# Stacking the high and low latent halves on 128 partitions, so that the key and value products use the full contraction depth

A Trainium2 kernel in raw Bass, reviewed for correctness before it was run.

## The reference

~~~python
import numpy as np
import jax
import jax.numpy as jnp
def _softmax(x, axis=-1):
    return jax.nn.softmax(x, axis=axis)
def _gelu(x):
    return jax.nn.gelu(x, approximate=True)
def _silu(x):
    return jax.nn.silu(x)
def _sigmoid(x):
    return jax.nn.sigmoid(x)
def _layernorm(x, axis=-1, eps=1e-05):
    m = jnp.mean(x, axis=axis, keepdims=True)
    v = jnp.var(x, axis=axis, keepdims=True)
    return (x - m) / jnp.sqrt(v + eps)
def _scatter_add(tgt, idx, src, axis=0):
    return tgt.at[idx].add(src)
def _segment_sum(src, seg, n):
    return jax.ops.segment_sum(src, seg, n)
kernel_name = 'mk_prb_d1_jaxref_r8_132ffe'
def setup_inputs(seed: int=0):
    np.random.seed(seed)
    _w = jnp.asarray
    def _L0_attn_setup():
        import jax, jax.numpy as jnp
        import numpy as np
        import math
        N_HEAD = 16
        WINDOW = 64
        SINK = 4
        def _sliding_window_sink_mask(T, window, sink):
            i = jnp.arange(T)[:, None]
            j = jnp.arange(T)[None, :]
            causal_band = (j <= i) & (j >= i - (window - 1))
            sink_cols = (j < sink) & (j <= i)
            return causal_band | sink_cols
        key = jax.random.key(seed)
        ks = jax.random.split(key, 6)
        B, T, C, L = (2, 256, 256, 64)
        s = 0.02
        return {'x': jax.random.normal(ks[0], (B, T, C), jnp.float32), 'Wq': jax.random.normal(ks[1], (C, C), jnp.float32) * s, 'Wkv_down': jax.random.normal(ks[2], (L, C), jnp.float32) * s, 'Wk_up': jax.random.normal(ks[3], (C, L), jnp.float32) * s, 'Wv_up': jax.random.normal(ks[4], (C, L), jnp.float32) * s, 'Wo': jax.random.normal(ks[5], (C, C), jnp.float32) * s}
    _L0_attn_in = _L0_attn_setup()
    def _L0_ffn_setup():
        import jax, jax.numpy as jnp
        import numpy as np
        EPS = 1e-06
        Q_B = 128.0
        def layer_norm(x):
            mean = jnp.mean(x, axis=-1, keepdims=True)
            var = jnp.var(x, axis=-1, keepdims=True)
            return (x - mean) / jnp.sqrt(var + EPS)
        def absmax_quant(x):
            gamma = jnp.max(jnp.abs(x), axis=-1, keepdims=True)
            x_hat = jnp.clip(x * Q_B / gamma, -Q_B + EPS, Q_B - EPS)
            return x_hat * gamma / Q_B
        def ternarize_weights(w):
            gamma = jnp.mean(jnp.abs(w))
            return jnp.sign(jnp.round(w / (gamma + EPS))) * gamma
        def bitlinear(x, w):
            xn = layer_norm(x)
            x_hat = xn + jax.lax.stop_gradient(absmax_quant(xn) - xn)
            w_hat = w + jax.lax.stop_gradient(ternarize_weights(w) - w)
            return jnp.einsum('bsd,od->bso', x_hat, w_hat)
        key = jax.random.key(seed)
        k1, k2, k3 = jax.random.split(key, 3)
        B, S, D = (4, 256, 256)
        x = jax.random.normal(k1, (B, S, D), dtype=jnp.float32)
        w_fc = jax.random.normal(k2, (4 * D, D), dtype=jnp.float32) / np.sqrt(D)
        w_proj = jax.random.normal(k3, (D, 4 * D), dtype=jnp.float32) / np.sqrt(4 * D)
        return {'x': x, 'w_fc': w_fc, 'w_proj': w_proj}
    _L0_ffn_in = _L0_ffn_setup()
    _d = {'L0_attn_x': _L0_attn_in['x'], 'L0_attn_Wq': _L0_attn_in['Wq'], 'L0_attn_Wkv_down': _L0_attn_in['Wkv_down'], 'L0_attn_Wk_up': _L0_attn_in['Wk_up'], 'L0_attn_Wv_up': _L0_attn_in['Wv_up'], 'L0_attn_Wo': _L0_attn_in['Wo'], 'L0_ffn_w_fc': _L0_ffn_in['w_fc'], 'L0_ffn_w_proj': _L0_ffn_in['w_proj']}
    _x0 = _d['L0_attn_x']
    _d['L0_attn_x'] = jax.random.normal(jax.random.fold_in(jax.random.key(seed), 1), (4, 256, 256), dtype=_x0.dtype)
    del _x0
    return _d
def reference(L0_attn_x, L0_attn_Wq, L0_attn_Wkv_down, L0_attn_Wk_up, L0_attn_Wv_up, L0_attn_Wo, L0_ffn_w_fc, L0_ffn_w_proj):
    def _L0_attn_ref(x, Wq, Wkv_down, Wk_up, Wv_up, Wo):
        import jax, jax.numpy as jnp
        import numpy as np
        import math
        N_HEAD = 16
        WINDOW = 64
        SINK = 4
        def _sliding_window_sink_mask(T, window, sink):
            i = jnp.arange(T)[:, None]
            j = jnp.arange(T)[None, :]
            causal_band = (j <= i) & (j >= i - (window - 1))
            sink_cols = (j < sink) & (j <= i)
            return causal_band | sink_cols
        B, T, C = x.shape
        H = N_HEAD
        hd = C // H
        q = (x @ Wq.T).reshape(B, T, H, hd).transpose(0, 2, 1, 3)
        latent = x @ Wkv_down.T
        k = (latent @ Wk_up.T).reshape(B, T, H, hd).transpose(0, 2, 1, 3)
        v = (latent @ Wv_up.T).reshape(B, T, H, hd).transpose(0, 2, 1, 3)
        att = jnp.einsum('bhqd,bhkd->bhqk', q, k) / math.sqrt(hd)
        mask = _sliding_window_sink_mask(T, WINDOW, SINK)
        att = jnp.where(mask[None, None], att, -jnp.inf)
        att = jax.nn.softmax(att, axis=-1)
        y = jnp.einsum('bhqk,bhkd->bhqd', att, v)
        y = y.transpose(0, 2, 1, 3).reshape(B, T, C)
        return y @ Wo.T
    def _L0_ffn_ref(x, w_fc, w_proj):
        import jax, jax.numpy as jnp
        import numpy as np
        EPS = 1e-06
        Q_B = 128.0
        def layer_norm(x):
            mean = jnp.mean(x, axis=-1, keepdims=True)
            var = jnp.var(x, axis=-1, keepdims=True)
            return (x - mean) / jnp.sqrt(var + EPS)
        def absmax_quant(x):
            gamma = jnp.max(jnp.abs(x), axis=-1, keepdims=True)
            x_hat = jnp.clip(x * Q_B / gamma, -Q_B + EPS, Q_B - EPS)
            return x_hat * gamma / Q_B
        def ternarize_weights(w):
            gamma = jnp.mean(jnp.abs(w))
            return jnp.sign(jnp.round(w / (gamma + EPS))) * gamma
        def bitlinear(x, w):
            xn = layer_norm(x)
            x_hat = xn + jax.lax.stop_gradient(absmax_quant(xn) - xn)
            w_hat = w + jax.lax.stop_gradient(ternarize_weights(w) - w)
            return jnp.einsum('bsd,od->bso', x_hat, w_hat)
        h = bitlinear(x, w_fc)
        h = jax.nn.gelu(h, approximate=False)
        return bitlinear(h, w_proj)
    x = L0_attn_x
    xn = _layernorm(x, axis=-1)
    x = x + _L0_attn_ref(xn, L0_attn_Wq, L0_attn_Wkv_down, L0_attn_Wk_up, L0_attn_Wv_up, L0_attn_Wo) + _L0_ffn_ref(xn, L0_ffn_w_fc, L0_ffn_w_proj)
    return x
_drawn_inputs = setup_inputs
def setup_inputs(seed=0):
    import zlib
    import numpy as np
    out = dict(_drawn_inputs(seed))
    spreads = {}
    factors = {'L0_attn_Wq': 8.0,
     'L0_attn_Wkv_down': 8.0,
     'L0_attn_Wk_up': 8.0,
     'L0_attn_Wv_up': 8.0,
     'L0_attn_Wo': 8.0}
    for name, (base, spread) in spreads.items():
        noise = np.random.default_rng([zlib.crc32(name.encode()), seed]).standard_normal(out[name].shape)
        drawn = base * np.exp(spread * noise) if base else spread * noise
        out[name] = jnp.asarray(drawn.astype(out[name].dtype))
    for name, factor in factors.items():
        out[name] = (out[name] * factor).astype(out[name].dtype)
    return out
~~~

## The kernel before

This version passed the check below.

Parts that the change does not touch are left out, as marked.

~~~python
import concourse.bass as bass
from concourse import mybir
from contextlib import ExitStack
B, T, C, L, H, F = 4, 256, 256, 64, 16, 1024
HD = C // H
P = 128
WINDOW, SINK = 64, 4
TT_ = T // P
CC = C // P
FC = F // P
G = 4
NT = H // G
BLK = 64
VW = HD + 1
QB = 128.0
LN_EPS, FFN_EPS = 1e-5, 1e-6
BIAS_ROWS = BLK + 2 * H + SINK
MASKED = -(2.0 ** 100)
NORM = 2.0 ** 8
KV_SCALE = 2.0 ** -6
LEAST = 2.0 ** -32
def layer_kernel(nc, x, wq, wkv, wku, wvu, wo, wfc, wproj, c_idf, c_idh, c_idb, c_mask0, c_mask1,
# ... lines 23 to 25 left out
    ALU = mybir.AluOpType
    ACT = mybir.ActivationFunctionType
    AX = mybir.AxisListType
    ctx = ExitStack()
    with ctx:
        def sb(name, shape, dt):
            return ctx.enter_context(nc.sbuf_tensor(name, shape, dt))
        def sem(name):
            return ctx.enter_context(nc.semaphore(name))
# ... lines 35 to 40 left out
        bias = sb("bias", [BIAS_ROWS, 2 * H + 1, P], bf16)
        mov = sb("mov", [BIAS_ROWS, T], bf16)
        rowlo = sb("rowlo", [P, 1], fp32)
        gmask = sb("gmask", [P, G], fp32)
        vsmask = sb("vsmask", [H * SINK, H], fp32)
        ones = sb("ones", [P, P], fp32)
        neghalf = sb("neghalf", [P, 5], fp32)
        wq_r = sb("wq_r", [P, CC, C], fp32)
        wkv_r = sb("wkv_r", [L, C], fp32)
        wku_r = sb("wku_r", [P, CC, L], fp32)
        wvu_r = sb("wvu_r", [P, CC, L], fp32)
        wo_r = sb("wo_r", [P, CC, C], fp32)
        wfc_r = sb("wfc_r", [P, FC, C], fp32)
        wpr_r = sb("wpr_r", [P, CC, F], fp32)
        wqT = sb("wqT", [P, 2, CC, H, 2, HD], fp16)
        wkvT = sb("wkvT", [P, 2, CC, L], fp16)
        wkT = sb("wkT", [L, 2, H, 2, HD], fp16)
        wvT = sb("wvT", [L, 2, C], fp16)
        woT = sb("woT", [P, 2, CC, C], fp16)
        neg_t = sb("neg_t", [P, 2, FC * C], fp16)
        tern = sb("tern", [P, 2, FC * C], fp16)
        fcT = sb("fcT", [P, CC, F], fp16)
        prT = sb("prT", [P, FC, C], fp16)
        wsum = sb("wsum", [P, 2, FC], fp32)
        gam = sb("gam", [P, 2], fp32)
        thr = sb("thr", [P, 2], fp32)
        nthr = sb("nthr", [P, 2], fp32)
# ... lines 68 to 89 left out
        gxq = sb("gxq", [P, TT_], fp32)
        gxr = sb("gxr", [P, TT_], fp32)
        ga1 = sb("ga1", [P, TT_], fp32)
        a1 = sb("a1", [P, TT_], fp32)
        txs = sb("txs", [P, TT_, C], fp32)
        xhT = sb("xhT", [P, CC, T], fp16)
        xlT = sb("xlT", [P, CC, T], fp16)
        thT = sb("thT", [P, CC, T], fp16)
        tlT = sb("tlT", [P, CC, T], fp16)
        latH = sb("latH", [L, T], fp16)
        latL = sb("latL", [L, T], fp16)
        latSH = sb("latSH", [L, H, SINK], fp16)
        latSL = sb("latSL", [L, H, SINK], fp16)
        qh = sb("qh", [P, NT * T], fp16)
        Q = sb("Q", [P, NT, T], fp16)
        KH = sb("KH", [P, NT, T], fp16)
        KL = sb("KL", [P, NT, T], fp16)
        BDH = sb("BDH", [P, NT, P], fp16)
        BDL = sb("BDL", [P, NT, P], fp16)
        VH = sb("VH", [P, 3, H, VW], fp16)
        VL = sb("VL", [P, 3, H, VW], fp16)
        vs32 = sb("vs32", [H * SINK, H, HD], fp32)
        VSH = sb("VSH", [H * SINK, H, VW], fp16)
        VSL = sb("VSL", [H * SINK, H, VW], fp16)
# ... lines 114 to 118 left out
        EH = sb("EH", [P, G, NT, T], fp16)
        EL = sb("EL", [P, G, NT, T], fp16)
        ES32 = sb("ES32", [H * SINK, T], fp32)
        ESH = sb("ESH", [H * SINK, T], fp16)
        ESL = sb("ESL", [H * SINK, T], fp16)
# ... lines 124 to 139 left out
        gh = sb("gh", [P, TT_], fp32)
        ghr = sb("ghr", [P, TT_], fp32)
        ga2 = sb("ga2", [P, TT_], fp32)
        a2 = sb("a2", [P, TT_], fp32)
        t2h = sb("t2h", [P, TT_, FC, P], fp16)
        t2l = sb("t2l", [P, TT_, FC, P], fp16)
        ring = [ctx.enter_context(nc.psum_tensor(f"ring{i}", [P, 2, 512], fp32)) for i in range(3)]
        aux = ctx.enter_context(nc.psum_tensor("aux", [P, 512], fp32))
        acc = ctx.enter_context(nc.psum_tensor("acc", [P, 512], fp32))
        ps_wq, ps_wku, ps_wvu = ring[0][:, 0, :], ring[0][0:L, 1, 0:C], ring[0][0:L, 1, C:2 * C]
        ps_wkv, ps_wo = ring[1][:, 0, 0:CC * L], ring[1][:, 1, :]
        def stage(name, per):
            return sem(name), per, 0
        primed = []
        def primed_stage(name, per):
            primed.append(sem(name))
            return primed[-1], per, 1
        ld_id = sem("ld_id"); ld_const = sem("ld_const"); ld_wf = sem("ld_wf"); ld_wp = sem("ld_wp")
        ld_w = [sem(f"ld_w{n}") for n in ("q", "kv", "ku", "vu", "o")]
        ld_x = stage("ld_x", 16); ld_res = stage("ld_res", 16); st_out = primed_stage("st_out", 16)
        memsets = sem("memsets")
        N_SET = 8
        N_CONST = 16 * 11
# ... lines 163 to 185 left out
        DF, DB = 7, 10
# ... lines 187 to 200 left out
        USES = (
# ... lines 202 to 209 left out
        NU = len(USES)
        assert NU % 3 == 0
        AT = {(n, i): u for u, (n, i, _) in enumerate(USES)}
        def take(eng, name, i, b, back, front):
            u = AT[(name, i)]
            v, cur = u, True
            while True:
# ... lines 217 to 229 left out
                for st, k in USES[v][2]:
                    if cur:
                        wait(eng, st, b + 1 if is_front else b, k)
                    elif is_front:
                        wait(eng, st, b, k)
# ... lines 235 to 245 left out
            with eng.Fori(0, B - 2) as b:
                body(b, True, True, True)
            body(B - 2, True, True, False)
            body(B - 1, True, False, False)
        block = ctx.enter_context(nc.Block())
        @block.sync
        def _(sp):
            sp.dma_start(idf[:], c_idf).then_inc(ld_id, 16)
            sp.dma_start(xin[:], x_v[0]).then_inc(ld_x[0], 16)
            sp.dma_start(wku_r[:], wku.rearrange("(c p) k -> p c k", p=P)).then_inc(ld_w[2], 16)
            sp.dma_start(wo_r[:], wo.rearrange("(c p) k -> p c k", p=P)).then_inc(ld_w[4], 16)
            sp.dma_start(wfc_r[:], wfc.rearrange("(c p) k -> p c k", p=P)).then_inc(ld_wf, 16)
            sp.dma_start(wpr_r[:], wproj.rearrange("(c p) k -> p c k", p=P)).then_inc(ld_wp, 16)
            for dst, src in ((rowlo, c_rowlo), (gmask, c_gmask), (vsmask, c_vsmask), (idh, c_idh), (VSH, c_vsones),
                             (idb, c_idb), (mask0, c_mask0), (mask1, c_mask1), (msink, c_msink), (mov, c_mov),
                             (bias, c_bias)):
                view = dst[:].bitcast(mybir.dt.uint16) if dst.dtype == bf16 else dst[:]
                sp.dma_start(view, src).then_inc(ld_const, 16)
            def body(b, back, front, rows):
                if back:
                    wait_before(sp, xa_ok, b)
                    sp.dma_start(xres[:], x_v[b]).then_inc(ld_res[0], 16)
                    wait(sp, o_ok, b)
                    sp.dma_start(out_v[b], ob[:]).then_inc(st_out[0], 16)
            schedule(sp, body)
            wait(sp, st_out, B - 1)
        @block.gpsimd
        def _(pool):
            for n, (dst, v) in enumerate(((neghalf, -0.5), (wsq, 0.0), (ones, 1.0), (BDH, 0.0), (BDL, 0.0),
                                          (VH, 1.0), (VL, 0.0), (VSL, 0.0))):
                nc.gpsimd.memset(dst[:], v).then_inc(memsets, 1)
            pool.wait_ge(memsets, N_SET)
            for s in primed:
# ... lines 279 to 284 left out
            def low_half(b, r):
# ... lines 286 to 291 left out
                nc.gpsimd.tensor_tensor(EL[at].rearrange("p g t q -> p g (t q)"), E32[:, r],
                                        EH[at].rearrange("p g t q -> p g (t q)"), ALU.subtract).then_inc(el_ok[0], 1)
            def body(b, back, front, rows):
                f = b + 1
                n = b + 2
# ... lines 297 to 341 left out
                if front:
                    if back:
                        wait(pool, pv, b)
                    wait_apart(pool, vs_ok, f, 1)
                    nc.gpsimd.tensor_copy(VSH[:, :, 0:HD], vs32[:]).then_inc(vs_ok[0], 1)
                    wait(pool, vs_ok, f, 2)
                    nc.gpsimd.tensor_tensor(VSL[:, :, 0:HD], vs32[:], VSH[:, :, 0:HD], ALU.subtract).then_inc(vs_ok[0], 1)
                if back:
                    wait(pool, ffn_ok, b)
# ... lines 351 to 353 left out
                    wait(pool, xa_ok, b)
                    wait(pool, att_ok, b)
                    wait_before(pool, st_out, b)
                    nc.gpsimd.tensor_tensor(ob[:], att[:], xff[:], ALU.add).then_inc(o_ok[0], 1)
            schedule(pool, body)
        @block.scalar
        def _(act):
            act.dma_start(wq_r[:], wq.rearrange("(c p) k -> p c k", p=P)).then_inc(ld_w[0], 16)
            act.dma_start(wkv_r[:], wkv).then_inc(ld_w[1], 16)
            act.dma_start(wvu_r[:], wvu.rearrange("(c p) k -> p c k", p=P)).then_inc(ld_w[3], 16)
            for n, w in enumerate((wq_r, wkv_r, wku_r, wvu_r, wo_r)):
                act.wait_ge(ld_w[n], 16)
                if n == 0:
                    act.wait_ge(memsets, N_SET)
                rows = w.shape[0]
                flat = w[:].rearrange("p a k -> p (a k)") if len(w.shape) == 3 else w[:]
                nc.scalar.activation(junk[0:rows, n, 0:flat.shape[1]], flat, ACT.Square, accum_out=wsq[0:rows, n, 0:1]).then_inc(w_sq, 1)
            wait(act, xn_ok, 0)
            act.dma_start(xin[:], x_v[1]).then_inc(ld_x[0], 16)
            act.wait_ge(scales, 1)
            act.wait_ge(w_tr, 2)
            nc.scalar.activation(wkvT[:, 0], ps_wkv.rearrange("p (c l) -> p c l", c=CC), ACT.Copy, scale=sc[:, 1:2]).then_inc(w_ev, 1)
            for c in range(CC):
                nc.scalar.activation(wqT[:, 0, c, :, :, :], ps_wq[:, c * C:(c + 1) * C].rearrange("p (h e) -> p h e", h=H).unsqueeze(2).to_broadcast([P, H, 2, HD]),
                                     ACT.Copy, scale=sc[:, 0:1]).then_inc(w_ev, 1)
            act.wait_ge(w_tr, 3)
            nc.scalar.activation(woT[:, 0], ps_wo.rearrange("p (c k) -> p c k", c=CC), ACT.Copy, scale=sc[:, 4:5]).then_inc(w_ev, 1)
            def up_weights():
                nc.scalar.activation(wkT[:, 0], ps_wku.rearrange("p (h e) -> p h e", h=H).unsqueeze(2).to_broadcast([L, H, 2, HD]),
                                     ACT.Copy, scale=sc[0:L, 2:3]).then_inc(w_ev, 1)
                nc.scalar.activation(wvT[:, 0], ps_wvu, ACT.Copy, scale=sc[0:L, 3:4]).then_inc(w_ev, 1)
            def body(b, back, front, rows):
                f = b + 1
                def exponentials(r):
                    gp, tp = divmod(r, 2)
                    at = (slice(None), slice(2 * gp, 2 * gp + 2), slice(2 * tp, 2 * tp + 2))
                    src = ring[AT[("p2", r)] % 3]
                    wait(act, s2, b, r + 1)
                    if r == 0:
                        wait_before(act, el_ok, b)
                    nc.scalar.activation(E32[:, r], src[:], ACT.Exp, scale=un[:, 0:1]).then_inc(ex[0], 1)
                    nc.scalar.activation(EH[at].rearrange("p g t q -> p g (t q)"), src[:], ACT.Exp, scale=un[:, 0:1]).then_inc(exh[0], 1)
                if back and rows:
                    wait(act, xn_ok, b + 1)
                    act.dma_start(xin[:], x_v[b + 2]).then_inc(ld_x[0], 16)
                if back:
                    for i in range(TT_):
# ... lines 401 to 404 left out
                        nc.scalar.activation(gl[:, i, :], ring[AT[("fc", i)] % 3][:].rearrange("p a n -> p (a n)"),
                                             ACT.Gelu, scale=a1[:, i:i + 1]).then_inc(gelu[0], 1)
                if front:
                    wait(act, tr_x, f)
                    src = ring[AT[("f_tr", 0)] % 3]
                    if back:
                        wait(act, mm_q, b)
                    nc.scalar.activation(xhT[:], src[:, 0, :].rearrange("p (c t) -> p c t", c=CC), ACT.Copy).then_inc(xh_ok[0], 1)
                    if back:
                        wait(act, fc, b)
                    nc.scalar.activation(thT[:], src[:, 1, :].rearrange("p (c t) -> p c t", c=CC), ACT.Copy).then_inc(th_ok[0], 1)
                    if not back:
                        up_weights()
                if back:
                    wait(act, s2s, b)
                    wait_before(act, pv, b)
                    for e in (ES32, ESH):
                        nc.scalar.activation(e[:], aux[0:H * SINK, 0:T], ACT.Exp, scale=un[0:H * SINK, 0:1]).then_inc(exs[0], 1)
                    for r in range(3):
                        exponentials(r)
                if front:
                    wait(act, mm_lat, f)
                    if back:
                        wait(act, mm_v, b)
                    nc.scalar.activation(latH[:], aux[0:L, 0:T], ACT.Copy).then_inc(lath_ok[0], 1)
                    nc.scalar.activation(latSH[:], aux[0:L, 0:SINK].unsqueeze(1).to_broadcast([L, H, SINK]),
                                         ACT.Copy).then_inc(lath_ok[0], 1)
                    if not back:
                        weights()
                if back:
                    exponentials(3)
                if front:
                    wait(act, mm_q, f)
                    if back:
                        wait(act, q_ok, b)
                    nc.scalar.activation(qh[:], ring[AT[("f_q", 0)] % 3][:].rearrange("p a n -> p (a n)"), ACT.Copy).then_inc(qh_ok[0], 1)
                    wait(act, mm_k, f)
                    if back:
                        wait(act, s2s, b)
                    nc.scalar.activation(KH[:].rearrange("p t n -> p (t n)"), ring[AT[("f_k", 0)] % 3][:].rearrange("p a n -> p (a n)"),
                                         ACT.Copy, scale=KV_SCALE).then_inc(kh_ok[0], 1)
                def hidden_high(i):
                    wait(act, tr_h, b, i + 1)
                    if i == 0:
                        wait_before(act, pr, b)
                    nc.scalar.activation(t2h[:, i].rearrange("p k n -> p (k n)"), hidden_slot(i, front)[:].rearrange("p a n -> p (a n)"),
                                         ACT.Copy).then_inc(t2h_ok[0], 1)
                if back:
                    hidden_high(0)
# ... lines 454 to 459 left out
                if front:
# ... lines 461 to 466 left out
                    nc.scalar.activation(VH[:, :, :, 0:HD], slot[:].rearrange("p a n -> p (a n)")[:, 0:3 * C]
                                         .rearrange("p (j h d) -> p j h d", j=3, h=H), ACT.Copy, scale=KV_SCALE).then_inc(vh_ok[0], 1)
                    if not back:
                        weights_transposed()
                def transposed_high():
                    wait(act, tr_y, b)
                    wait_before(act, mm_wo, b)
                    nc.scalar.activation(yhT[:], aux[:].rearrange("p (c t) -> p c t", c=CC), ACT.Copy).then_inc(yh_ok[0], 1)
                def ffn_scaled(i):
                    wait(act, pr, b, i + 1)
# ... lines 477 to 490 left out
                if back and rows:
# ... lines 492 to 494 left out
                    for i in range(TT_):
                        nc.scalar.activation(txs[:, i, :], cx[:, i, :], ACT.Copy, scale=gxq[:, i:i + 1]).then_inc(tx_ok[0], 1)
                if back and front:
                    wait(act, mm_wo, b)
                    wait_before(act, o_ok, b)
                    nc.scalar.activation(att[:], aux[:].rearrange("p (i c) -> p i c", i=TT_), ACT.Copy, scale=un[:, 1:2]).then_inc(att_ok[0], 1)
            def weights():
                act.wait_ge(undo, 1)
                act.wait_ge(ld_wf, 16)
                for c in range(FC):
                    nc.scalar.activation(tern[:, 0, c * C:(c + 1) * C], wfc_r[:, c, :], ACT.Abs,
                                         accum_out=wsum[:, 0, c:c + 1]).then_inc(w_abs, 1)
            def weights_transposed():
                for c, src in enumerate((acc[:], aux[:])):
                    act.wait_ge(w_tr, 4 + c)
                    nc.scalar.activation(fcT[:, c, :], src.bitcast(fp16), ACT.Copy).then_inc(w_ev, 1)
                for j, src in enumerate((acc[:], aux[:])):
                    act.wait_ge(w_tr, 6 + j)
                    nc.scalar.activation(prT[:, 4 * j:4 * j + 4, :], src.bitcast(fp16).rearrange("p (k c) -> p k c", k=4),
                                         ACT.Copy).then_inc(w_ev, 1)
            schedule(act, body)
        @block.vector
        def _(dve):
            def flat(t):
                return t.rearrange("p a n -> p (a n)")
            pro = [0]
# ... lines 521 to 528 left out
            def scale_factors():
                dve.wait_ge(roots, 1)
                nc.vector.tensor_scalar(sc[:], rsq[:], NORM, None, ALU.mult).then_inc(scales, 1)
                did_pro(nc.vector.tensor_scalar(rr[:, 0:1], root[:, 0:1], root[:, 2:3], 1.0 / (NORM ** 2 * HD ** 0.5), ALU.mult, ALU.mult))
                did_pro(nc.vector.tensor_scalar(rr[:, 1:2], root[:, 4:5], root[:, 3:4], NORM ** -2, ALU.mult, ALU.mult))
                settle_pro()
                nc.vector.tensor_scalar(un[:], rr[:], root[:, 1:2], 1.0 / (NORM * KV_SCALE), ALU.mult, ALU.mult).then_inc(undo, 1)
            def weight_low_halves(up):
                def low(ev, k, lo, src, hi):
                    dve.wait_ge(w_ev, ev)
                    nc.vector.scalar_tensor_tensor(out=lo, in0=src, scalar=sc[0:src.shape[0], k:k + 1], in1=hi,
                                                   op0=ALU.mult, op1=ALU.subtract).then_inc(w_lo, 1)
                if not up:
                    low(1, 1, wkvT[:, 1], ps_wkv.rearrange("p (c l) -> p c l", c=CC), wkvT[:, 0])
                    for c in range(CC):
                        for d in range(2):
                            low(3, 0, wqT[:, 1, c, :, d, :], ps_wq[:, c * C:(c + 1) * C].rearrange("p (h e) -> p h e", h=H), wqT[:, 0, c, :, d, :])
                else:
                    low(4, 4, woT[:, 1], ps_wo.rearrange("p (c k) -> p c k", c=CC), woT[:, 0])
                    for d in range(2):
                        low(6, 2, wkT[:, 1, :, d, :], ps_wku.rearrange("p (h e) -> p h e", h=H), wkT[:, 0, :, d, :])
                    low(6, 3, wvT[:, 1], ps_wvu, wvT[:, 0])
            def weights():
# ... lines 552 to 563 left out
            def ternary(n):
# ... lines 565 to 571 left out
                nc.vector.scalar_tensor_tensor(out=tern[:, n], in0=w, scalar=thr[:, n:n + 1], in1=neg_t[:, n],
                                               op0=ALU.is_gt, op1=ALU.subtract).then_inc(w_tern, 1)
            def body(b, back, front, rows):
                f = b + 1
                steps = {"f": 0, "b": 0}
                def did(ins, w):
                    steps[w] += 1
                    ins.then_inc((dve_f if w == "f" else dve_b)[0], 1)
                def settle(w, how=wait):
                    how(dve, dve_f if w == "f" else dve_b, b + 2 if w == "f" else b, steps[w])
# ... lines 582 to 616 left out
                def row_scale():
                    if back:
                        wait(dve, cx_ok, n)
                    else:
                        for i in range(TT_):
                            nc.vector.tensor_scalar(cx[:, i, :], xn[:, i, :], mv2[:, i, 0:1], None, ALU.subtract).then_inc(cx_ok[0], 1)
                        wait(dve, cx_ok, n)
                    if front:
# ... lines 625 to 636 left out
                if back:
                    wait(dve, mT, b)
                    wait_before(dve, s2s, b)
                    nc.vector.tensor_copy(mov[BLK:BLK + 2 * H, :], aux[BLK:BLK + 2 * H, 0:T // 2].bitcast(bf16)).then_inc(mT_ok[0], 1)
                if not (back or front):
                    row_stats()
# ... lines 643 to 647 left out
                def hidden_centred(i):
                    wait(dve, gelu, b, i + 1)
                    for j in range(2):
                        did(nc.vector.bn_stats(sth[:, i, j, :], gl[:, i, 512 * j:512 * j + 512]), "b")
                    settle("b", wait_apart)
                    did(nc.vector.bn_aggr(mvh[:, i, :], flat(sth[:, i])), "b")
                    settle("b")
                    nc.vector.tensor_scalar(ch[:, i, :], gl[:, i, :], mvh[:, i, 0:1], None, ALU.subtract).then_inc(ch_ok[0], 1)
                def latents_low():
                    wait(dve, mm_lat, f)
                    wait(dve, lath_ok, f)
                    nc.vector.tensor_tensor(latL[:], aux[0:L, 0:T], latH[:], ALU.subtract).then_inc(latl_ok[0], 1)
                    nc.vector.tensor_tensor(latSL[:], aux[0:L, 0:SINK].unsqueeze(1).to_broadcast([L, H, SINK]), latSH[:], ALU.subtract).then_inc(latl_ok[0], 1)
                def hidden_scaled(i):
                    wait(dve, ch_ok, b, i + 1)
                    if i == 0:
                        wait_before(dve, a2_ok, b)
                    nc.vector.tensor_reduce(out=gh[:, i:i + 1], in_=ch[:, i, :], axis=AX.X, op=ALU.max,
                                            apply_absolute_value=True).then_inc(gh_ok[0], 1)
                    wait(dve, gh_ok, b, i + 1)
                    did(nc.vector.reciprocal(ghr[:, i:i + 1], gh[:, i:i + 1]), "b")
                    if i == 1 and front:
# ... lines 670 to 672 left out
                def hidden_low(i):
                    wait(dve, t2h_ok, b, i + 1)
                    nc.vector.tensor_tensor(t2l[:, i].rearrange("p k n -> p (k n)"), hidden_slot(i, front)[:].rearrange("p a n -> p (a n)"),
                                            t2h[:, i].rearrange("p k n -> p (k n)"), ALU.subtract).then_inc(t2l_ok[0], 1)
                if back:
                    hidden_centred(0)
                if front:
                    wait(dve, tr_x, f)
                    src = ring[AT[("f_tr", 0)] % 3]
                    wait(dve, xh_ok, f)
                    nc.vector.tensor_tensor(xlT[:], src[:, 0, :].rearrange("p (c t) -> p c t", c=CC), xhT[:], ALU.subtract).then_inc(xl_ok[0], 1)
                    wait(dve, th_ok, f)
                    nc.vector.tensor_tensor(tlT[:], src[:, 1, :].rearrange("p (c t) -> p c t", c=CC), thT[:], ALU.subtract).then_inc(tl_ok[0], 1)
                if front and not back:
                    weight_low_halves(up=True)
# ... lines 688 to 737 left out
                if front:
# ... lines 739 to 743 left out
                    nc.vector.scalar_tensor_tensor(out=vs32[:], in0=ring[AT[("f_v", 0)] % 3][0:H * SINK, 1, C:2 * C].rearrange("p (h d) -> p h d", h=H), scalar=KV_SCALE,
                                                   in1=vsmask[:].unsqueeze(2).to_broadcast([H * SINK, H, HD]), op0=ALU.mult, op1=ALU.mult).then_inc(vs_ok[0], 1)
                if back:
                    wait(dve, yh_ok, b)
                    wait_before(dve, mm_wo, b)
                    nc.vector.tensor_tensor(ylT[:], aux[:].rearrange("p (c t) -> p c t", c=CC), yhT[:], ALU.subtract).then_inc(yl_ok[0], 1)
                if rows and back:
                    row_scale()
                if front:
# ... lines 753 to 761 left out
                    wait(dve, red1s, f)
                    nc.vector.tensor_tensor(flat(mm), flat(mx), flat(smx), ALU.max).then_inc(mm_ok[0], 1)
                    wait(dve, mm_ok, f)
                    if back:
# ... lines 766 to 768 left out
                    nc.vector.scalar_tensor_tensor(out=mhl[:, :, 1, :], in0=mm[:], scalar=-1.0, in1=mhl[:, :, 0, :],
                                                   op0=ALU.mult, op1=ALU.subtract).then_inc(m_ok[0], 1)
                if back and not front:
                    wait(dve, mm_wo, b)
# ... lines 773 to 780 left out
        def _(pe):
            def flat(t):
                return t.rearrange("p a n -> p (a n)")
            pe.wait_ge(ld_id, 16)
            pe.wait_ge(ld_w[0], 16)
            for c in range(CC):
                for r in range(CC):
                    last = nc.tensor.transpose(ps_wq[:, c * C + r * P:c * C + (r + 1) * P], wq_r[:, r, c * P:(c + 1) * P], idf[:])
            last.then_inc(w_tr, 1)
            pe.wait_ge(ld_w[1], 16)
            for c in range(CC):
                nc.tensor.transpose(ps_wkv[:, c * L:(c + 1) * L], wkv_r[:, c * P:(c + 1) * P], idf[0:L, 0:L])
            for n, (w, dst) in enumerate(((wku_r, ps_wku), (wvu_r, ps_wvu))):
                pe.wait_ge(ld_w[2 + n], 16)
                for r in range(CC):
                    last = nc.tensor.transpose(dst[:, r * P:(r + 1) * P], w[:, r, :], idf[:])
            last.then_inc(w_tr, 1)
            pe.wait_ge(ld_w[4], 16)
            for c in range(CC):
                for r in range(CC):
                    last = nc.tensor.transpose(ps_wo[:, c * C + r * P:c * C + (r + 1) * P], wo_r[:, r, c * P:(c + 1) * P], idf[:])
            last.then_inc(w_tr, 1)
            pe.wait_ge(w_sq, 5)
            nc.tensor.matmul(acc[:, 0:10], ones[:], flat(wsq), start=True, stop=True).then_inc(w_sqtot, 1)
            N_EV, N_LO = 6, 9
            HALVES = ((0, 0), (0, 1), (1, 0))
            def weight_totals():
                pe.wait_ge(w_abs, FC + 1)
                pe.wait_ge(bounds, 1)
                nc.tensor.matmul(acc[:, 0:2 * FC], ones[:], flat(wsum), start=True, stop=True).then_inc(w_tot, 1)
            def first_ternary():
                pe.wait_ge(w_tern, 1)
                pe.wait_ge(means, 1)
                wait(pe, latl_ok, 0)
                for c, dst in enumerate((acc[:], aux[:])):
                    for k in range(FC):
# ... lines 817 to 819 left out
            def second_ternary():
                pe.wait_ge(w_tern, 2)
                for j, dst in enumerate((acc[:], aux[:])):
                    pe.wait_ge(w_ev, N_EV + 1 + j)
                    for k in range(4):
                        for c in range(CC):
# ... lines 826 to 828 left out
            def body(b, back, front, rows):
# ... lines 830 to 875 left out
                    wait(pe, tx_ok, f)
                    for c in range(CC):
                        for i in range(TT_):
                            last = nc.tensor.transpose(s[:, 1, c * T + i * P:c * T + (i + 1) * P], txs[:, i, c * P:(c + 1) * P], idf[:])
                    last.then_inc(tr_x[0], 1)
                def latents():
                    wait(pe, xh_ok, f)
                    wait(pe, xl_ok, f)
                    if not back:
                        pe.wait_ge(w_lo, 1)
                    if back:
                        wait(pe, exs, b)
                    for n, (x_half, w_half) in enumerate(HALVES):
                        for c in range(CC):
                            last = nc.tensor.matmul(aux[0:L, 0:T], wkvT[:, w_half, c, :], (xhT, xlT)[x_half][:, c, :],
                                                    start=(n == 0 and c == 0), stop=(n == 2 and c == CC - 1))
                    last.then_inc(mm_lat[0], 1)
                if back:
                    fc_tile(0)
                    wait(pe, m_ok, b)
                    wait_before(pe, att_ok, b)
                    for i in range(TT_):
                        last = nc.tensor.transpose(aux[BLK:BLK + 2 * H, 0:T // 2].bitcast(bf16)[:, i * P:(i + 1) * P],
                                                   mhl[:, i].rearrange("p a h -> p (a h)"), idb[:])
# ... lines 900 to 928 left out
                        last.then_inc(s2[0], 1)
                        if front and r == 3:
                            latents()
                if front:
                    if not back:
                        transposed_rows()
                        latents()
                def q_products():
                    if not back:
                        pe.wait_ge(w_lo, 6)
                    s = slot("f_q")
                    for t in range(NT):
                        for n, (x_half, w_half) in enumerate(HALVES):
                            for c in range(CC):
                                last = nc.tensor.matmul(s[:, t // 2, (t % 2) * T:(t % 2 + 1) * T],
                                                        wqT[:, w_half, c, G * t:G * t + G].rearrange("p h d e -> p (h d e)"), (xhT, xlT)[x_half][:, c, :],
                                                        start=(n == 0 and c == 0), stop=(n == 2 and c == CC - 1), skip_group_check=True)
                    last.then_inc(mm_q[0], 1)
                def k_products():
                    wait(pe, lath_ok, f)
                    wait(pe, latl_ok, f)
                    if not back:
                        pe.wait_ge(w_lo, N_LO)
                    s = slot("f_k")
                    for t in range(NT):
                        for n, (l_half, w_half) in enumerate(HALVES):
                            last = nc.tensor.matmul(s[:, t // 2, (t % 2) * T:(t % 2 + 1) * T],
                                                    wkT[:, w_half, G * t:G * t + G].rearrange("p h d e -> p (h d e)"), (latH, latL)[l_half][:],
                                                    start=(n == 0), stop=(n == 2), skip_group_check=True)
                    last.then_inc(mm_k[0], 1)
                def hidden_transposed(i):
                    wait(pe, t2, b, i + 1)
                    if front:
                        slot("t2T", i)
                    else:
                        wait(pe, exh, b, 2 + i)
                    s = hidden_slot(i, front)
                    for k in range(FC):
# ... lines 967 to 1000 left out
                if back:
# ... lines 1002 to 1006 left out
                    if front:
                        wait(pe, exh, b)
                        wait(pe, latl_ok, f)
                        values(EH, ESH, ((VH, VSH), (VL, VSL)), True)
                        hidden_transposed(1)
# ... lines 1012 to 1016 left out
                                hidden_transposed(r - 1)
                        second_product(0)
                        second_product(1)
                    wait(pe, els, b)
                    wait(pe, el_ok, b)
                    values(EL, ESL, ((VH, VSH),), False)
                if front:
                    s = slot("f_v")
                    for j in range(3):
                        for n, (l_half, w_half) in enumerate(HALVES):
                            last = nc.tensor.matmul(s[:, j // 2, (j % 2) * C:(j % 2 + 1) * C], (latH, latL)[l_half][:, BLK * j:BLK * j + P],
                                                    wvT[:, w_half], start=(n == 0), stop=(n == 2), skip_group_check=True)
                    for n, (l_half, w_half) in enumerate(HALVES):
                        last = nc.tensor.matmul(s[0:H * SINK, 1, C:2 * C], (latSH, latSL)[l_half][:].rearrange("p h s -> p (h s)"), wvT[:, w_half],
                                                start=(n == 0), stop=(n == 2), skip_group_check=True)
                    last.then_inc(mm_v[0], 1)
                if back:
                    wait(pe, y_ok, b)
                    for c in range(CC):
                        for i in range(TT_):
                            last = nc.tensor.transpose(aux[:, c * T + i * P:c * T + (i + 1) * P], y[:, i, c * P:(c + 1) * P], idf[:])
                    last.then_inc(tr_y[0], 1)
                for i in range(TT_):
                    if back and front:
# ... lines 1041 to 1057 left out
                if front and not back:
                    pe.wait_ge(w_ev, N_EV + 4)
            schedule(pe, body)
def shape_constants():
# ... lines 1062 to 1074 left out
    k["c_msink"] = bf16_bits(np.tile(sink[0:P], (1, H)))
# ... lines 1076 to 1087 left out
    mov[0:BLK] = np.tile(np.eye(BLK), (1, T // BLK))
# ... lines 1089 to 1099 left out
_INS = ["L0_attn_x", "L0_attn_Wq", "L0_attn_Wkv_down", "L0_attn_Wk_up", "L0_attn_Wv_up", "L0_attn_Wo",
        "L0_ffn_w_fc", "L0_ffn_w_proj"]
def kernel(**inputs):
# ... lines 1103 to 1108 left out
    for name, a in {**given, **shape_constants()}.items():
        arrays[f"in_{name}"] = a
        args.append(nc.dram_tensor(f"in_{name}", a.shape, mybir.dt.from_np(a.dtype), kind="ExternalInput").ap())
    args.append(nc.dram_tensor("out_0", (B, T, C), mybir.dt.float32, kind="ExternalOutput").ap())
# ... lines 1113 to 1116 left out
~~~

## The change

The key, value and sink-value products each took three matmuls with a contraction of 64: high by high, high by low and low by high. The change writes the latent twice, on partitions 0–63 and 64–127, keeps the fp16 high part in the lower half and turns the upper half in place into the fp16 remainder. The up-projection weights are duplicated on both partition halves. One 128-row matmul then gives both products with the high weights, and one 64-row matmul adds the low weights. The saving is one matmul in three in `f_k` and `f_v`.

~~~diff
--- before.py
+++ after.py
@@ -46,17 +46,17 @@
         ones = sb("ones", [P, P], fp32)
         neghalf = sb("neghalf", [P, 5], fp32)
         wq_r = sb("wq_r", [P, CC, C], fp32)
         wkv_r = sb("wkv_r", [L, C], fp32)
-        wku_r = sb("wku_r", [P, CC, L], fp32)
-        wvu_r = sb("wvu_r", [P, CC, L], fp32)
+        wku_r = sb("wku_r", [P, CC, 2, L], fp32)
+        wvu_r = sb("wvu_r", [P, CC, 2, L], fp32)
         wo_r = sb("wo_r", [P, CC, C], fp32)
         wfc_r = sb("wfc_r", [P, FC, C], fp32)
         wpr_r = sb("wpr_r", [P, CC, F], fp32)
         wqT = sb("wqT", [P, 2, CC, H, 2, HD], fp16)
-        wkvT = sb("wkvT", [P, 2, CC, L], fp16)
-        wkT = sb("wkT", [L, 2, H, 2, HD], fp16)
-        wvT = sb("wvT", [L, 2, C], fp16)
+        wkvT = sb("wkvT", [P, 2, CC, 2, L], fp16)
+        wkT = sb("wkT", [P, 2, H, 2, HD], fp16)
+        wvT = sb("wvT", [P, 2, C], fp16)
         woT = sb("woT", [P, 2, CC, C], fp16)
         neg_t = sb("neg_t", [P, 2, FC * C], fp16)
         tern = sb("tern", [P, 2, FC * C], fp16)
         fcT = sb("fcT", [P, CC, F], fp16)
@@ -95,12 +95,10 @@
         xhT = sb("xhT", [P, CC, T], fp16)
         xlT = sb("xlT", [P, CC, T], fp16)
         thT = sb("thT", [P, CC, T], fp16)
         tlT = sb("tlT", [P, CC, T], fp16)
-        latH = sb("latH", [L, T], fp16)
-        latL = sb("latL", [L, T], fp16)
-        latSH = sb("latSH", [L, H, SINK], fp16)
-        latSL = sb("latSL", [L, H, SINK], fp16)
+        lat = sb("lat", [P, T], fp16)
+        latS = sb("latS", [P, H, SINK], fp16)
         qh = sb("qh", [P, NT * T], fp16)
         Q = sb("Q", [P, NT, T], fp16)
         KH = sb("KH", [P, NT, T], fp16)
         KL = sb("KL", [P, NT, T], fp16)
@@ -145,9 +143,9 @@
         t2l = sb("t2l", [P, TT_, FC, P], fp16)
         ring = [ctx.enter_context(nc.psum_tensor(f"ring{i}", [P, 2, 512], fp32)) for i in range(3)]
         aux = ctx.enter_context(nc.psum_tensor("aux", [P, 512], fp32))
         acc = ctx.enter_context(nc.psum_tensor("acc", [P, 512], fp32))
-        ps_wq, ps_wku, ps_wvu = ring[0][:, 0, :], ring[0][0:L, 1, 0:C], ring[0][0:L, 1, C:2 * C]
+        ps_wq, ps_wku, ps_wvu = ring[0][:, 0, :], ring[0][:, 1, 0:C], ring[0][:, 1, C:2 * C]
         ps_wkv, ps_wo = ring[1][:, 0, 0:CC * L], ring[1][:, 1, :]
         def stage(name, per):
             return sem(name), per, 0
         primed = []
@@ -251,9 +249,10 @@
         @block.sync
         def _(sp):
             sp.dma_start(idf[:], c_idf).then_inc(ld_id, 16)
             sp.dma_start(xin[:], x_v[0]).then_inc(ld_x[0], 16)
-            sp.dma_start(wku_r[:], wku.rearrange("(c p) k -> p c k", p=P)).then_inc(ld_w[2], 16)
+            for d in range(2):
+                sp.dma_start(wku_r[:, :, d, :], wku.rearrange("(c p) k -> p c k", p=P)).then_inc(ld_w[2], 16)
             sp.dma_start(wo_r[:], wo.rearrange("(c p) k -> p c k", p=P)).then_inc(ld_w[4], 16)
             sp.dma_start(wfc_r[:], wfc.rearrange("(c p) k -> p c k", p=P)).then_inc(ld_wf, 16)
             sp.dma_start(wpr_r[:], wproj.rearrange("(c p) k -> p c k", p=P)).then_inc(ld_wp, 16)
             for dst, src in ((rowlo, c_rowlo), (gmask, c_gmask), (vsmask, c_vsmask), (idh, c_idh), (VSH, c_vsones),
@@ -359,30 +358,31 @@
         @block.scalar
         def _(act):
             act.dma_start(wq_r[:], wq.rearrange("(c p) k -> p c k", p=P)).then_inc(ld_w[0], 16)
             act.dma_start(wkv_r[:], wkv).then_inc(ld_w[1], 16)
-            act.dma_start(wvu_r[:], wvu.rearrange("(c p) k -> p c k", p=P)).then_inc(ld_w[3], 16)
+            for d in range(2):
+                act.dma_start(wvu_r[:, :, d, :], wvu.rearrange("(c p) k -> p c k", p=P)).then_inc(ld_w[3], 16)
             for n, w in enumerate((wq_r, wkv_r, wku_r, wvu_r, wo_r)):
-                act.wait_ge(ld_w[n], 16)
+                act.wait_ge(ld_w[n], 32 if n in (2, 3) else 16)
                 if n == 0:
                     act.wait_ge(memsets, N_SET)
-                rows = w.shape[0]
-                flat = w[:].rearrange("p a k -> p (a k)") if len(w.shape) == 3 else w[:]
-                nc.scalar.activation(junk[0:rows, n, 0:flat.shape[1]], flat, ACT.Square, accum_out=wsq[0:rows, n, 0:1]).then_inc(w_sq, 1)
+                once = w[:, :, 0, :] if len(w.shape) == 4 else w[:] if len(w.shape) == 3 else w[:].unsqueeze(1)
+                rows, a, k = once.shape
+                nc.scalar.activation(junk[0:rows, n, 0:a * k].rearrange("p (a k) -> p a k", a=a), once, ACT.Square, accum_out=wsq[0:rows, n, 0:1]).then_inc(w_sq, 1)
             wait(act, xn_ok, 0)
             act.dma_start(xin[:], x_v[1]).then_inc(ld_x[0], 16)
             act.wait_ge(scales, 1)
             act.wait_ge(w_tr, 2)
-            nc.scalar.activation(wkvT[:, 0], ps_wkv.rearrange("p (c l) -> p c l", c=CC), ACT.Copy, scale=sc[:, 1:2]).then_inc(w_ev, 1)
+            nc.scalar.activation(wkvT[:, 0], ps_wkv.rearrange("p (c l) -> p c l", c=CC).unsqueeze(2).to_broadcast([P, CC, 2, L]), ACT.Copy, scale=sc[:, 1:2]).then_inc(w_ev, 1)
             for c in range(CC):
                 nc.scalar.activation(wqT[:, 0, c, :, :, :], ps_wq[:, c * C:(c + 1) * C].rearrange("p (h e) -> p h e", h=H).unsqueeze(2).to_broadcast([P, H, 2, HD]),
                                      ACT.Copy, scale=sc[:, 0:1]).then_inc(w_ev, 1)
             act.wait_ge(w_tr, 3)
             nc.scalar.activation(woT[:, 0], ps_wo.rearrange("p (c k) -> p c k", c=CC), ACT.Copy, scale=sc[:, 4:5]).then_inc(w_ev, 1)
             def up_weights():
-                nc.scalar.activation(wkT[:, 0], ps_wku.rearrange("p (h e) -> p h e", h=H).unsqueeze(2).to_broadcast([L, H, 2, HD]),
-                                     ACT.Copy, scale=sc[0:L, 2:3]).then_inc(w_ev, 1)
-                nc.scalar.activation(wvT[:, 0], ps_wvu, ACT.Copy, scale=sc[0:L, 3:4]).then_inc(w_ev, 1)
+                nc.scalar.activation(wkT[:, 0], ps_wku.rearrange("p (h e) -> p h e", h=H).unsqueeze(2).to_broadcast([P, H, 2, HD]),
+                                     ACT.Copy, scale=sc[:, 2:3]).then_inc(w_ev, 1)
+                nc.scalar.activation(wvT[:, 0], ps_wvu, ACT.Copy, scale=sc[:, 3:4]).then_inc(w_ev, 1)
             def body(b, back, front, rows):
                 f = b + 1
                 def exponentials(r):
                     gp, tp = divmod(r, 2)
@@ -425,10 +425,10 @@
                 if front:
                     wait(act, mm_lat, f)
                     if back:
                         wait(act, mm_v, b)
-                    nc.scalar.activation(latH[:], aux[0:L, 0:T], ACT.Copy).then_inc(lath_ok[0], 1)
-                    nc.scalar.activation(latSH[:], aux[0:L, 0:SINK].unsqueeze(1).to_broadcast([L, H, SINK]),
+                    nc.scalar.activation(lat[:], aux[:, 0:T], ACT.Copy).then_inc(lath_ok[0], 1)
+                    nc.scalar.activation(latS[:], aux[:, 0:SINK].unsqueeze(1).to_broadcast([P, H, SINK]),
                                          ACT.Copy).then_inc(lath_ok[0], 1)
                     if not back:
                         weights()
                 if back:
@@ -538,9 +538,10 @@
                     dve.wait_ge(w_ev, ev)
                     nc.vector.scalar_tensor_tensor(out=lo, in0=src, scalar=sc[0:src.shape[0], k:k + 1], in1=hi,
                                                    op0=ALU.mult, op1=ALU.subtract).then_inc(w_lo, 1)
                 if not up:
-                    low(1, 1, wkvT[:, 1], ps_wkv.rearrange("p (c l) -> p c l", c=CC), wkvT[:, 0])
+                    for d in range(2):
+                        low(1, 1, wkvT[:, 1, :, d, :], ps_wkv.rearrange("p (c l) -> p c l", c=CC), wkvT[:, 0, :, d, :])
                     for c in range(CC):
                         for d in range(2):
                             low(3, 0, wqT[:, 1, c, :, d, :], ps_wq[:, c * C:(c + 1) * C].rearrange("p (h e) -> p h e", h=H), wqT[:, 0, c, :, d, :])
                 else:
@@ -655,10 +656,10 @@
                     nc.vector.tensor_scalar(ch[:, i, :], gl[:, i, :], mvh[:, i, 0:1], None, ALU.subtract).then_inc(ch_ok[0], 1)
                 def latents_low():
                     wait(dve, mm_lat, f)
                     wait(dve, lath_ok, f)
-                    nc.vector.tensor_tensor(latL[:], aux[0:L, 0:T], latH[:], ALU.subtract).then_inc(latl_ok[0], 1)
-                    nc.vector.tensor_tensor(latSL[:], aux[0:L, 0:SINK].unsqueeze(1).to_broadcast([L, H, SINK]), latSH[:], ALU.subtract).then_inc(latl_ok[0], 1)
+                    nc.vector.tensor_tensor(lat[L:P], aux[L:P, 0:T], lat[L:P], ALU.subtract).then_inc(latl_ok[0], 1)
+                    nc.vector.tensor_tensor(latS[L:P], aux[L:P, 0:SINK].unsqueeze(1).to_broadcast([L, H, SINK]), latS[L:P], ALU.subtract).then_inc(latl_ok[0], 1)
                 def hidden_scaled(i):
                     wait(dve, ch_ok, b, i + 1)
                     if i == 0:
                         wait_before(dve, a2_ok, b)
@@ -790,21 +791,22 @@
             pe.wait_ge(ld_w[1], 16)
             for c in range(CC):
                 nc.tensor.transpose(ps_wkv[:, c * L:(c + 1) * L], wkv_r[:, c * P:(c + 1) * P], idf[0:L, 0:L])
             for n, (w, dst) in enumerate(((wku_r, ps_wku), (wvu_r, ps_wvu))):
-                pe.wait_ge(ld_w[2 + n], 16)
+                pe.wait_ge(ld_w[2 + n], 32)
                 for r in range(CC):
-                    last = nc.tensor.transpose(dst[:, r * P:(r + 1) * P], w[:, r, :], idf[:])
+                    last = nc.tensor.transpose(dst[:, r * P:(r + 1) * P], w[:, r].rearrange("p d l -> p (d l)"), idf[:])
             last.then_inc(w_tr, 1)
             pe.wait_ge(ld_w[4], 16)
             for c in range(CC):
                 for r in range(CC):
                     last = nc.tensor.transpose(ps_wo[:, c * C + r * P:c * C + (r + 1) * P], wo_r[:, r, c * P:(c + 1) * P], idf[:])
             last.then_inc(w_tr, 1)
             pe.wait_ge(w_sq, 5)
             nc.tensor.matmul(acc[:, 0:10], ones[:], flat(wsq), start=True, stop=True).then_inc(w_sqtot, 1)
-            N_EV, N_LO = 6, 9
+            N_EV, N_LO = 6, 10
             HALVES = ((0, 0), (0, 1), (1, 0))
+            STACKED = ((0, P), (1, L))
             def weight_totals():
                 pe.wait_ge(w_abs, FC + 1)
                 pe.wait_ge(bounds, 1)
                 nc.tensor.matmul(acc[:, 0:2 * FC], ones[:], flat(wsum), start=True, stop=True).then_inc(w_tot, 1)
@@ -881,14 +883,14 @@
                 def latents():
                     wait(pe, xh_ok, f)
                     wait(pe, xl_ok, f)
                     if not back:
-                        pe.wait_ge(w_lo, 1)
+                        pe.wait_ge(w_lo, 2)
                     if back:
                         wait(pe, exs, b)
                     for n, (x_half, w_half) in enumerate(HALVES):
                         for c in range(CC):
-                            last = nc.tensor.matmul(aux[0:L, 0:T], wkvT[:, w_half, c, :], (xhT, xlT)[x_half][:, c, :],
+                            last = nc.tensor.matmul(aux[:, 0:T], wkvT[:, w_half, c].rearrange("p d l -> p (d l)"), (xhT, xlT)[x_half][:, c, :],
                                                     start=(n == 0 and c == 0), stop=(n == 2 and c == CC - 1))
                     last.then_inc(mm_lat[0], 1)
                 if back:
                     fc_tile(0)
@@ -934,9 +936,9 @@
                         transposed_rows()
                         latents()
                 def q_products():
                     if not back:
-                        pe.wait_ge(w_lo, 6)
+                        pe.wait_ge(w_lo, 7)
                     s = slot("f_q")
                     for t in range(NT):
                         for n, (x_half, w_half) in enumerate(HALVES):
                             for c in range(CC):
@@ -950,12 +952,12 @@
                     if not back:
                         pe.wait_ge(w_lo, N_LO)
                     s = slot("f_k")
                     for t in range(NT):
-                        for n, (l_half, w_half) in enumerate(HALVES):
+                        for w_half, rows_ in STACKED:
                             last = nc.tensor.matmul(s[:, t // 2, (t % 2) * T:(t % 2 + 1) * T],
-                                                    wkT[:, w_half, G * t:G * t + G].rearrange("p h d e -> p (h d e)"), (latH, latL)[l_half][:],
-                                                    start=(n == 0), stop=(n == 2), skip_group_check=True)
+                                                    wkT[0:rows_, w_half, G * t:G * t + G].rearrange("p h d e -> p (h d e)"), lat[0:rows_],
+                                                    start=(w_half == 0), stop=(w_half == 1), skip_group_check=True)
                     last.then_inc(mm_k[0], 1)
                 def hidden_transposed(i):
                     wait(pe, t2, b, i + 1)
                     if front:
@@ -1022,14 +1024,14 @@
                     values(EL, ESL, ((VH, VSH),), False)
                 if front:
                     s = slot("f_v")
                     for j in range(3):
-                        for n, (l_half, w_half) in enumerate(HALVES):
-                            last = nc.tensor.matmul(s[:, j // 2, (j % 2) * C:(j % 2 + 1) * C], (latH, latL)[l_half][:, BLK * j:BLK * j + P],
-                                                    wvT[:, w_half], start=(n == 0), stop=(n == 2), skip_group_check=True)
-                    for n, (l_half, w_half) in enumerate(HALVES):
-                        last = nc.tensor.matmul(s[0:H * SINK, 1, C:2 * C], (latSH, latSL)[l_half][:].rearrange("p h s -> p (h s)"), wvT[:, w_half],
-                                                start=(n == 0), stop=(n == 2), skip_group_check=True)
+                        for w_half, rows_ in STACKED:
+                            last = nc.tensor.matmul(s[:, j // 2, (j % 2) * C:(j % 2 + 1) * C], lat[0:rows_, BLK * j:BLK * j + P],
+                                                    wvT[0:rows_, w_half], start=(w_half == 0), stop=(w_half == 1), skip_group_check=True)
+                    for w_half, rows_ in STACKED:
+                        last = nc.tensor.matmul(s[0:H * SINK, 1, C:2 * C], latS[0:rows_].rearrange("p h s -> p (h s)"), wvT[0:rows_, w_half],
+                                                start=(w_half == 0), stop=(w_half == 1), skip_group_check=True)
                     last.then_inc(mm_v[0], 1)
                 if back:
                     wait(pe, y_ok, b)
                     for c in range(CC):
~~~

## The check

The check is the build for the chip, then a run in the instruction-level simulator with its race detector on. The run must end, and the outputs must be finite and agree with the reference within bounds. The ways it can end:

A. it passes
B. a data race: two accesses to the same memory (SBUF, PSUM or DRAM) that nothing orders, a PSUM bank conflict among them
C. a semaphore race: a wait that different increments can meet, or an increment or clear that is not ordered with a wait and can change what the wait sees
D. deadlock or hang: instructions wait on each other for ever, whether the build finds the cycle, the simulator stops, or the run times out
E. NaN or inf turns up in an output or on the way
F. wrong values: finite, but they differ from the reference by more than the check allows
G. a read of memory that was never written or still holds another tile's data, or an access out of bounds
H. the build refuses the kernel: no space, an operand or instruction that the hardware rules do not allow, or a check of the builder such as low-precision accumulation
I. the chip stops the program with an error

## The review, before the run

**`aux`, now written on all 128 partitions.** This is the main new hazard. `latents()` used to write `aux[0:L, 0:T]` and now writes `aux[:, 0:T]`. Partitions 64–95 hold the transposed maxima, which DVE copies into `mov`.
- PE runs `latents()` after score block `r == 3`. Those score products consume `mov`, so PE must already have waited on `mT_ok`. That wait is in lines not shown, but the previous version needed it for the same read.
- ACT's read of the sink scores is covered by `wait(pe, exs, b)`.
- Before the next PE write to `aux`, `k_products`, `first_ternary` and the call to `values` with front set all wait on `latl_ok`.
- DVE starts only after `wait(dve, lath_ok, f)`, by which time both ACT reads are done, so the two engines do not meet in the bank.
- The group opens with one `start` over all four quadrants. The earlier users of the bank are finished by then.

**`lat` and `latS`, now written by two engines.**
- ACT writes 128 rows. DVE waits on `lath_ok`, then overwrites rows 64–127 in place.
- PE waits on both semaphores before `f_k`. `f_v` follows in PE order.
- ACT's next write waits on `mm_v`. PE reached that point only after `latl_ok`, so the new ACT-after-DVE write is ordered through PE.
- The first trip has no earlier reader.

**Semaphore counts.**
- `w_lo`: two for `wkvT`, four for `wqT`, one for `woT`, two for `wkT`, one for `wvT`, which makes 10. The waits are 2 (`wkvT` complete), 7 (through `woT`) and `N_LO = 10`. All three match.
- `w_ev` still has 6 increments before the ternary work.
- `ld_w[2]` and `ld_w[3]` get two DMAs of 16 each. ACT and PE both wait for 32, the full total, so no partial completion can satisfy a wait.
- A stale `w_lo` wait before `f_tr` is implausible. `woT` and the up-projection low halves are produced after `tr_x` on DVE, so `f_tr` cannot use `ring[0]` or `ring[1]`.

**Interleaved DMA destinations.** `wku_r[:, :, 0, :]` and `wku_r[:, :, 1, :]` interleave but share no byte. `EH[at]` already has interleaved blocks touched by ACT and Pool at once, and that version passed.

**Layouts.**
- The transpose input `w[:, r]` flattens to `[128, 128]`. Its output row `d*64 + l` gives two copies of the weight.
- `wkvT[:, w_half, c]` flattens `(d l)` in the same order, so `aux` rows `l` and `64 + l` are equal.
- The four-dimensional broadcasts have the same form as the existing `wqT` one.
- `sc` covers 128 partitions, since `wqT` already uses it that way.

**Products.** `STACKED` gives hi·hi plus lo·hi over 128 rows, then hi·lo over 64 rows. These are the same three terms as before. Rows 64–127 of the low weights are written and never used. Both row counts start at partition 0, so no two different row tiles write one bank.

**Uninitialised reads.** Every row of `lat`, `wkT` and `wvT` that PE reads is written first.

**Partition starts.** Both DVE latent operations have every operand at partition 64 and only one PSUM input. That is within the limit of one PSUM tensor input stated in the Trainium skill's page "PSUM — Partial Sum Buffer".

**Space.** Raw weights add 1024 bytes per partition and `wkvT` adds 512, while the latents give back 640. The net is 896 bytes. An estimate of the total, with the hidden tiles guessed, is about 188 KiB against roughly 208 KiB usable.

**Least trust.** The squared-norm activation now passes `once` as a three-dimensional operand together with `accum_out`. Every earlier visible use was flattened to two dimensions. The Trainium skill's page "ScalarE activation tables: per-element evaluation and per-set limits" says the accumulator sums along the free dim. Summing over both free dims into one value per row is the natural reading. Only copy `d = 0` is summed, so the norm is unchanged.

Chances: A 87%, B 4%, C 1%, D 1%, E 1%, F 2%, G 1%, H 3%, I 0%.
Forecast: A.

## The result

The version passed the check.

## An earlier try

An earlier version of this change failed with a data race:

~~~text
PsumBankConflict: PSUM bank conflict (core 0): PE WRITE(ring1) and the earlier DVE READ(ring1) both use PSUM bank 3, partitions 0-31, and nothing orders them: the earlier instruction is DVE instruction #33 and engine PE is only synchronized with DVE instructions through #31. Two engines may not access one 2048-byte PSUM bank within the same 32-partition quadrant at the same time, reads included and whether or not their bytes overlap (here partitions 0-127 on DVE and 0-127 on PE): the bank is one single-ported RAM per partition and the hardware does not arbitrate. On trn2 the NEFF runs to completion and NRT reports TRAINIUM_NC_ERROR_TYPE_PSUM_COLLISION (NRT_EXEC_COMPLETED_WITH_ERR, code 1004), a colliding read can return corrupted data and a colliding Activation or DVE write is mostly dropped; measured for every pairing of a PE write, an Activation read or write and a DVE read or write in one block, clean across quadrants and across banks. Order the two with a semaphore wait, or put them on different banks. (neuron-cc's scheduler fences such pairs, in a pass concourse does not run; Tile serializes the accesses to each PSUM bank.)
[cut]
~~~

From that version to this one:

~~~diff
--- before.py
+++ after.py
@@ -931,19 +931,19 @@
                         last.then_inc(s2[0], 1)
                         if front and r == 3:
                             latents()
                 if front:
                     if not back:
                         transposed_rows()
                         latents()
                 def q_products():
                     if not back:
-                        pe.wait_ge(w_lo, 6)
+                        pe.wait_ge(w_lo, 7)
                     s = slot("f_q")
                     for t in range(NT):
                         for n, (x_half, w_half) in enumerate(HALVES):
                             for c in range(CC):
                                 last = nc.tensor.matmul(s[:, t // 2, (t % 2) * T:(t % 2 + 1) * T],
                                                         wqT[:, w_half, c, G * t:G * t + G].rearrange("p h d e -> p (h d e)"), (xhT, xlT)[x_half][:, c, :],
                                                         start=(n == 0 and c == 0), stop=(n == 2 and c == CC - 1), skip_group_check=True)
                     last.then_inc(mm_q[0], 1)
                 def k_products():
~~~

## Which parts matter

Each of these was run through the same check:

- the change without its part at lines 149 to 370 (from `ps_wq, ps_wku, ps_wvu = ring[0][:, 0, :], ring[0][0:L, 1, 0:C], ring[0`) of the kernel before: was refused by the build ("AssertionError: in_.size() = 16384, out.size() = 32768 in_.shape = (128, 2, 64), out.shape = (128, 2, 2, 64) /   line 1113, in kernel: layer_kernel(nc, *args) /   line 249, in layer_kernel: @block.sync")

## Why

**The threshold in `q_products`.** This place is decided by a run. DVE makes the low halves in code order, and each `low(...)` adds one to `w_lo`. Before the change the running counts were 1 after `wkvT`, 5 after the four `wqT` pieces, 6 after `woT`, 8 after `wkT` and 9 after `wvT`. The new loop `for d in range(2):` around the `wkvT` low half adds one increment, so the counts become 2, 6, 7, 9 and 10.

The first trip's `q_products` reads no `woT`. Its old wait of 6 reached one step past `wqT`, to the DVE instruction that reads `ps_wo`, which is `ring[1][:, 1, :]`. With ring tensors of two banks each, that is bank 3. The wait therefore kept PE from overwriting a bank that DVE was still reading.

The earlier try left this threshold at 6 while the counts had moved, so 6 meant only "`wqT` complete". The tool reported `PE WRITE(ring1) and the earlier DVE READ(ring1) both use PSUM bank 3`. It named DVE instruction #33, with PE synchronized only through #31.

The code order fits. `xlT`, `tlT` and the `woT` low half follow each other on DVE, and PE's last wait shown before `q_products` that reaches past the six increments is `xl_ok`. If #33 is the `woT` low half and waits are not numbered, #31 is `xlT`. Of that try, the part shown differs from the passing version only in `pe.wait_ge(w_lo, 7)`, which restores the order.

**The other two thresholds.** `latents()` waits for 2, so both copies of the low `wkvT` are written before PE reads them. `N_LO` is 10, so both `wkT` pieces and `wvT` are done before `f_k`, and before `f_v` behind it on PE. Left a step short, neither wait would by itself cover the last low half. Other waits may still cover it: `xlT` follows the `wkvT` low halves on DVE, so the wait on `xl_ok` in `latents()` reaches past them, and the wait on `latl_ok` in `k_products` may do the same for `wvT`. Neither slip was run.

**`lat` and `latS` in place.** ACT writes 128 rows. DVE waits on `wait(dve, lath_ok, f)` and then overwrites rows 64–127. PE waits on both `lath_ok` and `latl_ok` in `k_products`, and `f_v` comes later on PE. ACT's next write waits on `mm_v`, which PE raises only after those waits, so it is also ordered after DVE's write. A PE wait on `lath_ok` alone could let PE read rows that DVE is changing, unless a wait in the lines left out covers them; not run.

**The doubled loads.** `ld_w[2]` and `ld_w[3]` each get two increments of 16, and both PE and ACT wait for the full 32. A wait of 16 could be met before both copies had landed; not run.

**Numbers.** `(d l)` flattens the same way in `wku_r`, `wvu_r` and `wkvT`, so rows `l` and `64 + l` of the latent and of the weights agree. `STACKED` then sums the same three products as before: high by high and low by high over 128 rows, then high by low over 64. The squared norms use `w[:, :, 0, :]`, one copy only. Including both copies would double the sums for `wku_r` and `wvu_r` and change the scales; not run.

**What the evidence leaves open.** The run without lines 149 to 370 was refused over a DMA size, 16384 against 32768. It shows that the old single load does not fit the widened `wku_r`, and says nothing about ordering. The slots of `f_k` and `f_v` and the wait on `mT_ok` lie in lines left out, so for them the pass is the only witness.

## On a chip

The norm activation now accumulates over two free dimensions in one instruction, and each product group mixes a 128-row and a 64-row matmul in one PSUM bank. The simulator accepted both, but whether the chip treats them alike rests on nothing shown. The bank order itself matters there: the Trainium skill's page "PSUM — Partial Sum Buffer" says that colliding accesses are not arbitrated and that colliding reads mostly get wrong data.

## The review in hindsight

The forecast was right. The deciding step was the count "two for `wkvT`, four for `wqT`, one for `woT`, two for `wkT`, one for `wvT`, which makes 10", set against waits of 2, 7 and 10. That count separates this version from the earlier try, where the middle wait was still 6.

One weakness is real. The review wrote "7 (through `woT`)" without saying why `q_products` should wait for `woT`, which it never reads. The reason is the bank: `ps_wo` lies in `ring[1]`, where the first `f_q` slot appears to fall: the earlier try's message names a PE write to `ring1`, and raising this wait removed it. A reader checking only operands could have judged 6 to be enough, since `wqT` is complete at 6.

The place given the least trust, the norm activation over a three-dimensional operand, passed. The riskiest threshold got half a sentence.

## What to carry to other kernels

When a change adds an increment to a counting semaphore, recompute every later threshold on it, not only the first and the last. For each wait, ask which buffers it frees as well as which operands it delivers. In the earlier try, a wait one short still covered every operand PE read and lost the guard on a PSUM bank that DVE could still be reading.
